# A change to a kernel

A Trainium2 kernel in raw Bass. Each change is traced through the code before it is run; then its result is given, and at the end why.

## The inputs

The reference program's inputs, by name, type and shape:

~~~text
x: float32 [8, 256, 128]
cond_1024: float32 [8, 128]
ctx_1024: float32 [8, 64, 128]
mask_BxS_bf0: bool [8, 256]
mask_BxS2_bf0: bool [8, 64]
L0_xcond_q_mu: float32 [1, 1, 128]
L0_xcond_q_logsig: float32 [1, 1, 128]
L0_xcond_lnkv_g: float32 [128]
L0_xcond_lnkv_b: float32 [128]
L0_xcond_lnq_g: float32 [128]
L0_xcond_lnq_b: float32 [128]
L0_xcond_lnm_g: float32 [128]
L0_xcond_lnm_b: float32 [128]
L0_xcond_lnp_g: float32 [128]
L0_xcond_lnp_b: float32 [128]
L0_xcond_wk: float32 [128, 128]
L0_xcond_bk: float32 [128]
L0_xcond_wv: float32 [128, 128]
L0_xcond_bv: float32 [128]
L0_xcond_wq: float32 [128, 128]
L0_xcond_bq: float32 [128]
L0_xcond_wu: float32 [128, 128]
L0_xcond_bu: float32 [128]
L0_xcond_w1: float32 [128, 128]
L0_xcond_b1: float32 [128]
L0_xcond_w2: float32 [128, 128]
L0_xcond_b2: float32 [128]
L0_ffn_Wq: float32 [128, 1024]
L0_ffn_bq: float32 [1024]
L0_ffn_Wk: float32 [128, 1024]
L0_ffn_bk: float32 [1024]
L0_ffn_Wv: float32 [128, 1024]
L0_ffn_bv: float32 [1024]
L0_ffn_Wr: float32 [128, 16]
L0_ffn_br: float32 [16]
L0_ffn_Wo: float32 [256, 128]
L0_ffn_bo: float32 [128]
L1_xcond_W_att: float32 [256, 128]
L1_xcond_V_att: float32 [128, 1]
L1_xcond_Wi: float32 [256, 384]
L1_xcond_Uh: float32 [128, 384]
L1_xcond_b: float32 [384]
L1_ffn_router_w: float32 [128, 8]
L1_ffn_w1: float32 [8, 128, 512]
L1_ffn_w2: float32 [8, 512, 128]
L2_xcond_n1_w: float32 [6, 256, 128]
L2_xcond_n1_b: float32 [6, 256]
L2_xcond_n2_w: float32 [6, 256, 128]
L2_xcond_n2_b: float32 [6, 256]
L2_xcond_n3_w: float32 [6, 256, 128]
L2_xcond_n3_b: float32 [6, 256]
L2_xcond_qkv_w: float32 [6, 384, 128]
L2_xcond_so_w: float32 [6, 128, 128]
L2_xcond_cq_w: float32 [6, 128, 128]
L2_xcond_ck_w: float32 [6, 128, 128]
L2_xcond_cv_w: float32 [6, 128, 128]
L2_xcond_co_w: float32 [6, 128, 128]
L2_xcond_f1_w: float32 [6, 512, 128]
L2_xcond_f1_b: float32 [6, 512]
L2_xcond_f2_w: float32 [6, 128, 512]
L2_xcond_f2_b: float32 [6, 128]
L2_ffn_w_qkv: float32 [128, 384]
L2_ffn_w_o: float32 [128, 128]
L2_ffn_g1: float32 [128]
L2_ffn_b1: float32 [128]
L2_ffn_wg: float32 [128, 8]
L2_ffn_w1: float32 [8, 128, 512]
L2_ffn_bb1: float32 [8, 512]
L2_ffn_w2: float32 [8, 512, 128]
L2_ffn_bb2: float32 [8, 128]
L2_ffn_g2: float32 [128]
L2_ffn_b2: float32 [128]
L3_xcond_attn1_wq: float32 [128, 1024]
L3_xcond_attn1_wk: float32 [128, 1024]
L3_xcond_attn1_wv: float32 [128, 1024]
L3_xcond_attn1_wo: float32 [1024, 128]
L3_xcond_attn1_bo: float32 [128]
L3_xcond_attn2_wq: float32 [128, 1024]
L3_xcond_attn2_wk: float32 [128, 1024]
L3_xcond_attn2_wv: float32 [128, 1024]
L3_xcond_attn2_wo: float32 [1024, 128]
L3_xcond_attn2_bo: float32 [128]
L3_xcond_ff_w1: float32 [128, 1024]
L3_xcond_ff_b1: float32 [1024]
L3_xcond_ff_w2: float32 [512, 128]
L3_xcond_ff_b2: float32 [128]
L3_xcond_norm1_w: float32 [128, 256]
L3_xcond_norm1_b: float32 [256]
L3_xcond_norm2_w: float32 [128, 256]
L3_xcond_norm2_b: float32 [256]
L3_xcond_norm3_w: float32 [128, 256]
L3_xcond_norm3_b: float32 [256]
L3_ffn_weight: float32 [128, 128]
~~~

## The kernel

This version passes the check below. Parts that the changes do not touch are left out, as marked.

~~~python
from contextlib import ExitStack, contextmanager
import numpy as np
import concourse.bass as bass
from concourse import mybir
ALU = mybir.AluOpType
ACT = mybir.ActivationFunctionType
AX = mybir.AxisListType
F32 = mybir.dt.float32
BF16 = mybir.dt.bfloat16
U8 = mybir.dt.uint8
U32 = mybir.dt.uint32
ds = bass.ds
P = 128
D = 128
B, S = 8, 256
C = 64
TILES = B * S // P
PAIRS = B // 2
PT = 4
PTOK = PT * P
H = 16
GROUP = 4
E, EF = 8, 4
EPS = 1e-5
HALVES = (slice(0, 64), slice(64, P))
# ... lines 26 to 36 left out
        sig = Signals(nc, ctx)
# ... lines 38 to 41 left out
        for first in runs:
# ... lines 43 to 48 left out
        self.engine, self.sem, self.n = engine, sem, 0
# ... lines 50 to 53 left out
def norm_vector(dve, sig, steps, tag, src, w, out, tiles=PT, rows=P):
    for t in range(tiles):
        last = dve.bn_stats(w["stats"][0:rows, t, :], src(t))
    steps.after(last)
    for t in range(tiles):
        last = dve.bn_aggr(w["mv"][0:rows, t, :], w["stats"][0:rows, t, :])
# ... lines 60 to 62 left out
        last = dve.tensor_scalar(out(t), src(t), w["mv"][0:rows, t, 0:1], w["rstd"][0:rows, t, :],
                                 ALU.subtract, ALU.mult)
    last.then_inc(sig[tag + "_normed"], 1)
    dve.wait_ge(sig[tag + "_normed"], 1)
def norm_pool(pool, sig, tag, w, tiles=PT, rows=P):
# ... lines 68 to 73 left out
def turn_tensor(pe, ident, bank, src, tiles=PT, rows=P, width=P):
    for t in range(tiles):
        last = pe.transpose(bank[0:width, t * rows:(t + 1) * rows], src(t), ident[0:rows, 0:rows])
# ... lines 77 to 79 left out
        "stats": sb(name + "_stats", [P, PT, 6]), "mv": sb(name + "_mv", [P, PT, 2]),
        "veps": sb(name + "_veps", [P, PT, 1]), "rstd": sb(name + "_rstd", [P, PT, 1]),
    }
def prob_cols(h, first, n=P):
# ... lines 84 to 87 left out
        self.tag, self.units, self.chunks, self.rounds = tag, units, chunks, rounds
# ... lines 89 to 92 left out
def attention_tensor(pe, sig, a, psum, m, probs, heads_out=None):
    tag = a.tag
    def max_scores(u, h):
        if h == 0 and u < a.copies:
            pe.wait_ge(sig[tag + "_bf_queries_ready"], u + 1)
        n = u * GROUP + h
        if n >= 2:
            pe.wait_ge(sig[tag + "_row_max_ready"], n - 1)
        for out, products in a.max_products(u, h):
            for i, (lhsT, rhs) in enumerate(products):
                last = pe.matmul(psum[:, n % 2, out], lhsT, rhs, start=i == 0, stop=i == len(products) - 1)
        last.then_inc(sig[tag + "_max_scores_ready"], 1)
# ... lines 105 to 160 left out
def attention_scalar(act, sig, a, psum, probs, heads_out=None):
# ... lines 162 to 182 left out
def attention_vector(dve, sig, a, psum, m, rsum, out, then=None):
    tag = a.tag
    def row_max(u):
        for h in range(GROUP):
            n = u * GROUP + h
            dve.wait_ge(sig[tag + "_max_scores_ready"], n + 1)
            scores = psum[:, n % 2, 0:a.groups * a.width].rearrange("p (g k) -> p g k", g=a.groups)
            dve.tensor_reduce(m[:, n * a.groups:(n + 1) * a.groups], scores, AX.X, ALU.max)\
               .then_inc(sig[tag + "_row_max_ready"], 1)
# ... lines 192 to 222 left out
    cos, sin = np.cos(ang).T, np.sin(ang).T
# ... lines 224 to 231 left out
    cos, sin = rope_tables()
# ... lines 233 to 242 left out
    keys = lambda table: np.concatenate([np.tile(table, (1, 2)), np.tile(table[:, :C], (1, 2))], 1)
    cos, sin = keys(cos), keys(sin)
# ... lines 245 to 253 left out
def slot_attention(nc, dram, X, psum, cst):
    with ExitStack() as ctx:
        def sb(name, shape, dt=F32):
            return ctx.enter_context(nc.sbuf_tensor("s0_" + name, shape, dt))
# ... lines 258 to 262 left out
        context = sb("context", [P, PAIRS, D])
        ones = sb("ones", [P, 1])
        stats, mv = sb("stats", [P, PAIRS, PT, 6]), sb("mv", [P, PAIRS, PT, 2])
# ... lines 266 to 269 left out
        kT, v = sb("kT", [P, PAIRS * P]), sb("v", [P, PAIRS, D])
        slots, sn, snT = sb("slots", [P, PAIRS, PT, D]), sb("sn", [P, PAIRS, PT, D]), sb("snT", [P, PAIRS, PTOK])
        qT, ex, attn = sb("qT", [P, PAIRS, PTOK]), sb("ex", [P, PAIRS, S]), sb("attn", [P, PAIRS, S])
# ... lines 273 to 275 left out
        hT = sb("hT", [P, PAIRS, PTOK])
# ... lines 277 to 517 left out
def top_heads(nc, dram, X, psum, cst):
    with ExitStack() as ctx:
        def sb(name, shape, dt=F32):
            return ctx.enter_context(nc.sbuf_tensor("h0_" + name, shape, dt))
# ... lines 522 to 524 left out
        n0, n1 = norm_buffers(sb, "n0"), norm_buffers(sb, "n1")
# ... lines 526 to 538 left out
        t2, tT = sb("t2", [P, 2, D]), sb("tT", [P, S])
        qT, kT = sb("qT", [P, 2, S]), sb("kT", [P, 2, S])
# ... lines 541 to 672 left out
                    norm_pool(pool, sig, "n1", n1, tiles=2)
# ... lines 674 to 681 left out
                    norm_vector(dve, sig, steps, "n1", xb, n1, lambda t: t2[:, t, :], tiles=2)
# ... lines 683 to 708 left out
def attentive_gru(nc, dram, X, psum, cst):
    with ExitStack() as ctx:
        def sb(name, shape, dt=F32):
            return ctx.enter_context(nc.sbuf_tensor("g1_" + name, shape, dt))
        wa = sb("wa", [P, 2, D])
# ... lines 714 to 721 left out
        stats, mv = sb("stats", [P, TILES, 6]), sb("mv", [P, TILES, 2])
# ... lines 723 to 733 left out
        gh, kept, tr, tz, u, u2, cand, omz, zh, part = (sb(n, [P, B]) for n in ("gh", "kept", "tr", "tz", "u", "u2", "cand", "omz", "zh", "part"))
# ... lines 735 to 980 left out
def switch_experts(nc, dram, X, psum, cst):
    with ExitStack() as ctx:
        def sb(name, shape, dt=F32):
            return ctx.enter_context(nc.sbuf_tensor("s1_" + name, shape, dt))
        sent = nc.dram_tensor("s1_sent", (E * CAP, D), F32, kind="Internal").ap()
        back = nc.dram_tensor("s1_back", (E * CAP, D), F32, kind="Internal").ap()
        wr, number, before, ones = sb("wr", [P, E]), sb("number", [P, E]), sb("before", [P, P]), sb("ones", [P, P])
# ... lines 988 to 990 left out
        XN = sb("xn", [P, TILES, D])
# ... lines 992 to 995 left out
        earlier = sb("earlier", [P, TILES, E])
        gate, expert = sb("gate", [P, TILES]), sb("expert", [P, TILES])
        place3, place = sb("place3", [P, TILES, E]), sb("place", [P, TILES])
        keep, slot, away = sb("keep", [P, TILES]), sb("slot", [P, TILES]), sb("away", [P, TILES])
# ... lines 1000 to 1156 left out
L2_FF = 4
OWN = 2 * GROUP
UNITS = OWN + GROUP
NARROW = {"head": 0, "spare": 4, "keep": 8, "unit": 10, "less": 12, "far": 14}
NARROW_COLS = 16
W_A = {"q": 0, "qs": 128, "k": 256, "ks": 384, "v": 512}
W_C = {"so": 0, "cq": 128, "cqs": 256, "ck": 384, "cks": 512, "cv": 640}
W_F = {"co": 0, "f1": 128, "f2": 640}
# ... lines 1165 to 1170 stand in the diff
    spare = np.stack([(q % 32 == L2_DH * ((j + 1) % GROUP)) for j in range(GROUP)], 1)
    unit = np.stack([spare[:, i] | spare[:, i + 2] for i in range(2)], 1)
    return np.concatenate([head, spare, ~unit, unit, -1.0 * ~unit, -NEG * unit], 1).astype(np.float32)
class Slot:
    def __init__(self, n, own=True, following=True, context=True, cross=True, ff=True):
        self.own, self.following, self.context, self.cross, self.ff = own, following, context, cross, ff
        self.pair, self.buf, self.layer = n % PAIRS, n % 2, n // PAIRS % 2
        self.next_pair, self.next_buf, self.next_layer = (n + 1) % PAIRS, (n + 1) % 2, (n + 1) // PAIRS % 2
        self.mid_pair, self.mid_layer = (n - 1) % PAIRS, (n - 1) // PAIRS % 2
        self.late_pair, self.late_layer = (n - 2) % PAIRS, (n - 2) // PAIRS % 2
class Unit:
    def __init__(self, i, slot, k, first_exp):
        self.i, self.slot, self.k = i, slot, k
        self.own = k < OWN
        self.b, self.j = divmod(k, GROUP) if self.own else (0, k - OWN)
        self.chunks = 2 if self.own else 1
        self.tiles, self.width = (2, S) if self.own else (PT, C)
        self.first_exp = first_exp
        self.spare = L2_DH * ((self.j + 1) % GROUP)
class Course:
    def __init__(self, slots):
        self.slots, self.units, self.at = slots, [], {}
        exps = 0
        for i, slot in enumerate(slots):
            for k in range(UNITS):
                if slot.own if k < OWN else slot.cross:
                    self.at[i, k] = len(self.units)
                    self.units.append(Unit(len(self.units), i, k, exps))
                    exps += self.units[-1].chunks
# ... lines 1200 to 1210 stand in the diff
                self.uses.append(("turn", u + 1, 0))
        self.place = {use: n for n, use in enumerate(self.uses)}
    def bank(self, use):
        return MAXIMA + self.place[use] % 2
    def before(self, i, what):
        return sum({"own": s.own, "following": s.following, "context": s.context, "cross": s.cross, "ff": s.ff}[what]
                   for s in self.slots[:i])
def dit_layers(nc, dram, X, psum, cst):
    with ExitStack() as ctx:
        def sb(name, shape, dt=F32):
            return ctx.enter_context(nc.sbuf_tensor("l2_" + name, shape, dt))
# ... lines 1222 to 1226 left out
        n1, n2, n3 = (norm_buffers(sb, n) for n in ("n1", "n2", "n3"))
# ... lines 1228 to 1230 left out
        with ExitStack() as first:
            def early(name, shape, dt=F32):
                return first.enter_context(nc.sbuf_tensor("l2_" + name, shape, dt))
# ... lines 1234 to 1298 left out
        xn = [sb(n, [P, PT, D]) for n in ("xn1", "xn2", "xn3")]
        xnT = [sb(n, [P, PTOK]) for n in ("xn1T", "xn2T", "xn3T")]
        t1, t2, tc1, tc2 = sb("t1", [P, PTOK]), sb("t2", [P, PTOK]), sb("tc1", [P, PTOK]), sb("tc2", [P, PTOK])
        tk1, tk2, far = sb("tk1", [P, 2 * C]), sb("tk2", [P, 2 * C]), sb("far", [P, PTOK])
        qT, kT = sb("qT", [P, 2, PTOK]), sb("kT", [P, PTOK])
        cqT, ckT = sb("cqT", [P, PTOK]), sb("ckT", [P, 2 * C])
        qmb, cqmb = sb("qmb", [P, 2, GROUP, PTOK], BF16), sb("cqmb", [P, GROUP, PTOK], BF16)
        keys, ckeys = sb("keys", [P, 2, 2, PTOK]), sb("ckeys", [P, 2, 2 * C])
        kb, ckb = sb("kb", [P, 2, 2, PTOK], BF16), sb("ckb", [P, 2, 2 * C], BF16)
        v, cv = sb("v", [P, 2, PT, H, 32]), sb("cv", [P, 2, H, 32])
        qm = sb("qm", [P, 2, PTOK])
# ... lines 1310 to 1314 left out
        co, coT = sb("co", [P, PT, D]), sb("coT", [P, PTOK])
        hT = sb("hT", [P, L2_FF, PTOK])
# ... lines 1317 to 1355 left out
        def wa(name, parity):
            return W[0][:, parity, W_A[name]:W_A[name] + P]
        def wc(name, parity):
            return W[1][:, parity, W_C[name]:W_C[name] + P]
        def wf(name, parity, i=0):
            return W[2][:, parity, W_F[name] + P * i:W_F[name] + P * i + P]
        def group(g):
            return slice(32 * g, 32 * g + 32)
# ... lines 1364 to 1367 left out
        def course(slots, layers=None):
            c = Course(slots)
            units, at, count = c.units, c.at, len(c.units)
            with engines_pass(nc) as (block, sig):
# ... lines 1372 to 1389 left out
                def weights(engine, landed, s, odd, even):
                    if layers is not None and s >= odd:
                        engine.wait_ge(sig[landed + ("_odd" if s < even else "_even")], 32)
                @block.tensor
                def _(pe):
                    shared = []
                    def shared_bank(*next_readers):
                        for name, n in shared:
                            pe.wait_ge(sig[name], n)
                        shared[:] = next_readers
# ... lines 1400 to 1410 left out
                    def max_scores(u, g):
                        if u >= count:
                            return
                        x = units[u]
                        s = slots[x.slot]
                        if g == 0:
                            if x.own:
                                done = c.before(x.slot, "following") - 1
                                if done >= 0 and x.b == 0:
                                    pe.wait_ge(sig["bf_queries_ready"], GROUP * done + x.j + 1)
                                    pe.wait_ge(sig["bf_keys_ready"], 2 * done + min(x.j + 1, 2))
                            else:
                                done = c.before(x.slot, "context")
                                pe.wait_ge(sig["cross_bf_queries_ready"], GROUP * done + x.j + 1)
                                pe.wait_ge(sig["cross_bf_keys_ready"], 2 * done + min(x.j + 1, 2))
                        bank = spare_bank(("max", u, g))
                        for t in range(x.tiles):
                            if x.own:
                                queries = qmb[group(g), s.buf, x.j, S * x.b + P * t:S * x.b + P * t + P]
                                far_keys = kb[group(g), s.buf, x.j % 2, S * x.b:S * x.b + S]
                            else:
                                queries = cqmb[group(g), x.j, P * t:P * t + P]
                                far_keys = ckb[group(g), x.j % 2, C * (t // 2):C * (t // 2) + C]
                            last = pe.matmul(psum[:, bank, x.width * t:x.width * (t + 1)], queries, far_keys,
                                             start=True, stop=True)
                        last.then_inc(sig["max_scores_ready"], 1)
                    def turn_max(u):
                        if u >= count:
                            return
                        x = units[u]
                        pe.wait_ge(sig["row_max_ready"], GROUP * (u + 1))
                        bank = spare_bank(("turn", u, 0))
                        for t in range(x.tiles):
                            maxima = m[:, x.j, t, :] if x.own else cm[:, x.j, t, :]
# ... lines 1445 to 1451 stand in the diff
                        if x.own:
                            done = c.before(x.slot, "following") - 1
                            if done >= 0 and x.k < 2:
# ... lines 1455 to 1475 stand in the diff
                        x = units[u]
                        s = slots[x.slot]
                        pe.wait_ge(sig["probs_ready"], x.first_exp + x.chunks)
                        if x.own:
                            done = c.before(x.slot, "following")
                            if done and x.k == 0:
                                pe.wait_ge(sig["v_taken"], done)
                        elif x.j == 0:
                            pe.wait_ge(sig["cross_v_taken"], c.before(x.slot, "context") + 1)
# ... lines 1485 to 1504 left out
                    def turn(src, name):
                        for t in range(PT):
                            last = pe.transpose(psum[:, SHARED, P * t:P * t + P], src[:, t, :], cst["ident"][:])
                        last.then_inc(sig[name], 1)
                    def whole(weight, src, name):
                        pe.matmul(psum[:, SHARED, :], weight, src, start=True, stop=True).then_inc(sig[name], 1)
                    def by_token(srcT, weight, name):
                        for t in range(PT):
# ... lines 1513 to 1523 stand in the diff
                            u = at.get((i, 0))
                            if i:
                                pe.wait_ge(sig["values_taken"], u if u is not None else count)
                            shared_bank(("coT_ready", nf + 1))
                            turn(co, "co_turned")
                        if k == 3 and s.context:
                            shared_bank(("query_sin_taken", nx + 1))
                            whole(wc("cqs", s.mid_layer), xnT[1][:], "cqs_projected")
                        if k == 4 and s.following:
                            pe.wait_ge(sig["n1_normed"], nn + 1)
                            shared_bank(("n1_modulated", 2 * (nn + 1)))
                            turn(xn[0], "n1_turned")
                        if k == 5 and s.following:
                            pe.wait_ge(sig["n1_modulated"], 2 * (nn + 1))
                            weights(pe, "w_next", i, 3, 7)
                            shared_bank(("q_cos_taken", nn + 1))
                            whole(wa("q", s.next_layer), xnT[0][:], "q_projected")
# ... lines 1541 to 1557 stand in the diff
                            turn(o, "o_turned")
                        if k == 11 and s.own:
                            weights(pe, "w_context", i, 4, 8)
                            pe.wait_ge(sig["oT_ready"], no + 1)
                            shared_bank(("so_added", no + 1))
                            by_token(oT, wc("so", s.layer), "so_projected")
                    def chain_late(s, i, k):
                        nf, nx, nn = (c.before(i, w) for w in ("ff", "context", "following"))
                        if k == 0 and s.context:
# ... lines 1567 to 1569 left out
                            context = ctxT[:, 2 * C * pair:2 * C * pair + 2 * C]
# ... lines 1571 to 1574 left out
                        if k == 1 and s.context:
                            pe.wait_ge(sig["n2_normed"], nx + 1)
                            shared_bank(("n2_modulated", 2 * (nx + 1)))
                            turn(xn[1], "n2_turned")
                        if k == 2 and s.context:
                            pe.wait_ge(sig["n2_modulated"], 2 * (nx + 1))
# ... lines 1581 to 1586 left out
                        if k == 5 and s.ff:
                            pe.wait_ge(sig["n3_normed"], nf + 1)
                            shared_bank(("n3_modulated", 2 * (nf + 1)))
                            turn(xn[2], "n3_turned")
                        if k == 6 and s.following:
# ... lines 1592 to 1608 stand in the diff
                                for g in range(GROUP):
                                    max_scores(0, g)
# ... lines 1611 to 1635 stand in the diff
                            if u + 1 == count:
                                turn_values(u - 1)
                                values(u)
                                turn_values(u)
                def root(pool, n, w, done):
                    pool.wait_ge(sig[n + "_var_ready"], done + 1)
                    pool.tensor_scalar(w["veps"][:], w["mv"][:, :, 1:2], EPS, 1.0, ALU.add, ALU.mult)\
                        .then_inc(sig[n + "_veps_ready"], 1)
                    pool.wait_ge(sig[n + "_veps_ready"], done + 1)
                    pool.tensor_tensor(w["rstd"][:], w["veps"][:], cst["mhalf"][:], ALU.pow).then_inc(sig[n + "_rstd_ready"], 1)
                @block.gpsimd
                def _(pool):
                    def far_keys(i, src, cols, rows, out, name, done):
# ... lines 1649 to 1653 left out
                        pool.wait_ge(sig[name], done)
                    far_keys.n = 0
                    for i, s in enumerate(slots):
                        nf, nx, nn = (c.before(i, w) for w in ("ff", "context", "following"))
                        if s.context:
                            root(pool, "n2", n2, nx)
                            pool.wait_ge(sig["ck_taken"], nx + 1)
                            pool.tensor_tensor(ckT[:], tk1[:], tk2[:], ALU.add).then_inc(sig["ckT_ready"], 1)
                            pool.wait_ge(sig["ckT_ready"], nx + 1)
# ... lines 1663 to 1667 left out
                        if s.context:
                            pool.wait_ge(sig["query_sin_taken"], nx + 1)
                            pool.tensor_tensor(cqT[:], tc1[:], tc2[:], ALU.add).then_inc(sig["cqT_ready"], 1)
# ... lines 1671 to 1679 left out
                            pool.tensor_tensor(qT[:, s.next_buf, :], t1[:], t2[:], ALU.add).then_inc(sig["qT_ready"], 1)
                            pool.wait_ge(sig["k_sin_taken"], nn + 1)
                            pool.tensor_tensor(kT[:], t1[:], t2[:], ALU.add).then_inc(sig["kT_ready"], 1)
# ... lines 1683 to 1687 left out
                def _(act):
# ... lines 1689 to 1707 left out
                    def modulate(n, part, parity, pair, done, dst):
                        act.wait_ge(sig[n + "_turned"], done + 1)
                        for b in range(2):
                            act.activation(dst[:, S * b:S * b + S], psum[:, SHARED, S * b:S * b + S], ACT.Identity,
                                           bias=shift(part, parity, pair, b), scale=gain(part, parity, pair, b))\
                                .then_inc(sig[n + "_modulated"], 1)
                    def lone_queries(src, dst, j, name):
                        act.activation(dst[:, j, :], src, ACT.Identity, bias=column("spare", j), scale=column("head", j))\
                            .then_inc(sig[name], 1)
                    def unit_keys(src, dst, i, name):
                        act.activation(dst[:, i, :], src, ACT.Identity, bias=column("unit", i), scale=column("keep", i))\
                            .then_inc(sig[name], 1)
                    def copy_turned(src_name, dst, name, done):
                        act.wait_ge(sig[src_name], done + 1)
                        act.copy(dst[:], psum[:, SHARED, :]).then_inc(sig[name], 1)
                    def gelus(s, done):
                        act.activation(warm[:, 2 * done + 1:2 * done + 2], cst["mhalf"][:, 0, :], ACT.Gelu)
                        for f in range(L2_FF):
                            act.wait_ge(sig["hidden_ready"], L2_FF * done + f + 1)
                            at_bias = 2 * B + f
# ... lines 1728 to 1795 stand in the diff
                def _(dve):
                    steps = Steps(dve, sig["vector_steps"])
                    def row_max(u, g):
                        if u >= count:
                            return
                        x = units[u]
                        dve.wait_ge(sig["max_scores_ready"], GROUP * u + g + 1)
                        place = (m if x.own else cm)[:, x.j, :, 32 * g + x.spare:32 * g + x.spare + 1].rearrange("p t a -> p (t a)")
                        dve.tensor_reduce(place, psum[:, c.bank(("max", u, g)), 0:x.tiles * x.width]
                                          .rearrange("p (t k) -> p t k", t=x.tiles), AX.X, ALU.min)\
                            .then_inc(sig["row_max_ready"], 1)
                    def place_max(u):
# ... lines 1808 to 1811 left out
                        if x.own:
                            if c.before(x.slot, "following") and x.k == 0:
                                dve.wait_ge(sig["qT_ready"], c.before(x.slot, "following"))
                            queries, cols = qT[:, s.buf, S * x.b:S * x.b + S], S
                        else:
                            if x.j == 0:
                                dve.wait_ge(sig["cqT_ready"], c.before(x.slot, "context") + 1)
# ... lines 1819 to 1823 left out
                    def turned(u):
                        tiles = units[u].tiles
# ... lines 1826 to 1842 left out
                    def stats(n, w, pair):
                        for t in range(PT):
                            last = dve.bn_stats(w["stats"][:, t, :], Y[:, PT * pair + t, :])
                        steps.after(last)
                        for t in range(PT):
                            last = dve.bn_aggr(w["mv"][:, t, :], w["stats"][:, t, :])
                        last.then_inc(sig[n + "_var_ready"], 1)
                    def apply(n, w, pair, done, dst):
                        dve.wait_ge(sig[n + "_rstd_ready"], done + 1)
                        for t in range(PT):
                            last = dve.tensor_scalar(dst[:, t, :], Y[:, PT * pair + t, :], w["mv"][:, t, 0:1],
                                                     w["rstd"][:, t, :], ALU.subtract, ALU.mult)
                        last.then_inc(sig[n + "_normed"], 1)
                    def rotated(projected, done, table, first, cols, dst, name=None):
                        dve.wait_ge(sig[projected], done + 1)
                        last = dve.tensor_tensor(dst[:], psum[:, SHARED, first:first + cols], cst[table](cols), ALU.mult)
                        if name:
                            last.then_inc(sig[name], 1)
                    def residual(projected, pair, name, done):
                        dve.wait_ge(sig[projected], done + 1)
                        dve.tensor_tensor(tokens(pair), tokens(pair), by_tile(SHARED), ALU.add).then_inc(sig[name], 1)
                        dve.wait_ge(sig[name], done + 1)
                    def chain_early(s, i, k):
                        nf, nx, nn = (c.before(i, w) for w in ("ff", "context", "following"))
                        if k == 0 and s.context:
                            stats("n2", n2, s.mid_pair)
                        if k == 1 and s.context:
                            apply("n2", n2, s.mid_pair, nx, xn[1])
# ... lines 1871 to 1903 stand in the diff
                        for k in range(UNITS):
                            u = at.get((i, k))
                            if u is None:
                                chain_early(s, i, k)
                                chain_late(s, i, k)
                                continue
                            if u == 0:
                                for g in range(GROUP):
                                    row_max(0, g)
# ... lines 1913 to 1923 stand in the diff
                            if u + 1 == count:
                                invert_sums(u - 1)
                                normalise(u - 1)
                                invert_sums(u)
# ... lines 1928 to 1938 left out
def top2_block(nc, dram, X, psum, cst):
    with ExitStack() as ctx:
        def sb(name, shape, dt=F32):
            return ctx.enter_context(nc.sbuf_tensor("f2_" + name, shape, dt))
# ... lines 1943 to 1951 left out
        n0, n1, n2 = (norm_buffers(sb, n) for n in ("n0", "n1", "n2"))
# ... lines 1953 to 1956 left out
        qT, kT = sb("qT", [P, PTOK]), sb("kT", [P, 2, PTOK])
        qm, qmb = sb("qm", [P, 2 * GROUP, PTOK]), sb("qmb", [P, 2 * GROUP, PTOK], BF16)
# ... lines 1959 to 1965 left out
        hm, hT = sb("hm", [P, PT, D]), sb("hT", [P, PTOK])
# ... lines 1967 to 1992 left out
        with nc.Fori(0, PAIRS) as pair:
# ... lines 1994 to 2018 left out
            with engines_pass(nc) as (block, sig):
# ... lines 2020 to 2094 left out
                def _(dve):
# ... lines 2096 to 2101 left out
                    def tiles(bank):
# ... lines 2103 to 2105 left out
                    dve.tensor_copy(qT[:], psum[:, 2, :]).then_inc(sig["qT_ready"], 1)
# ... lines 2107 to 2162 left out
def glu_block(nc, dram, X, psum, cst):
    with ExitStack() as ctx:
        def sb(name, shape, dt=F32):
            return ctx.enter_context(nc.sbuf_tensor("l3_" + name, shape, dt))
# ... lines 2167 to 2178 left out
        n0, n1, n2, n3 = (norm_buffers(sb, n) for n in ("n0", "n1", "n2", "n3"))
# ... lines 2180 to 2182 left out
        xn = sb("xn", [P, PT, D])
        xnT = sb("xnT", [P, PTOK])
        qT, kT = sb("qT", [P, L3_CH, PTOK]), sb("kT", [P, L3_CH, PTOK])
# ... lines 2186 to 2193 left out
        hT = kT[:, 0:L3_FF, :]
# ... lines 2195 to 2333 left out
                    def modulate(n, i):
                        act.wait_ge(sig[n + "_turned"], 1)
                        for b in range(2):
                            act.activation(xnT[:, S * b:S * b + S], psum[:, 7, S * b:S * b + S], ACT.Identity,
                                           bias=shift(i, b), scale=gain(i, b)).then_inc(sig[n + "_modulated"], 1)
# ... lines 2339 to 2375 left out
                    def residual(n, bank, i):
                        steps.after(dve.tensor_tensor(Y[:], Y[:], rows_b[:, i, :].unsqueeze(1).to_broadcast([P, PT, D]),
                                                      ALU.add))
                        dve.wait_ge(sig[n], 1)
                        steps.after(dve.tensor_tensor(Y[:], Y[:], psum[:, bank, :].rearrange("p (t d) -> p t d", t=PT),
                                                      ALU.add))
# ... lines 2382 to 2403 left out
def ternary_linear(nc, dram, X, psum, cst):
    with ExitStack() as ctx:
        def sb(name, shape, dt=F32):
            return ctx.enter_context(nc.sbuf_tensor("t3_" + name, shape, dt))
# ... lines 2408 to 2414 left out
        q, qT = sb("q", [P, PT, D]), sb("qT", [P, PTOK])
# ... lines 2416 to 2495 left out
def program(nc, dram, phases=None):
    with ExitStack() as ctx:
        def sb(name, shape, dt=F32):
            return ctx.enter_context(nc.sbuf_tensor(name, shape, dt))
        X = sb("x_tokens", [P, TILES, D])
        psum = ctx.enter_context(nc.psum_tensor("psum", [P, 8, 512], F32))
        ident, neg_ident, ident_bf = sb("ident", [P, P]), sb("neg_ident", [P, P], BF16), sb("ident_bf", [P, P], BF16)
        cos, sin = sb("cos", [P, PTOK + 2 * C]), sb("sin", [P, PTOK + 2 * C])
# ... lines 2504 to 2570 left out
    f2 = turned(a["L2_xcond_f2_w"]).reshape(L2_LAYERS, L2_FF, P, D).transpose(0, 2, 1, 3).reshape(L2_LAYERS, P, L2_FF * D)
# ... lines 2572 to 2604 left out
~~~

## The check

Each version is built for the chip and then run in the instruction-level simulator with its race detector on. The run must end, and the outputs must be finite and agree with the reference within bounds. A version can fail by a data race, a semaphore race, a deadlock, NaN or inf, wrong values, a read of memory that it has not written, or a refusal by the build. The simulator fills memory that was never written with NaN and refuses most reads of bytes that still belong to an earlier tile.

## Change 1, to the kernel above

~~~diff
--- before.py
+++ after.py
@@ -1165,6 +1165,7 @@
 W_ENDS = (0, 640, 1408, 2560)
 LAYER_ENDS = (0, 2 * B, 4 * B, 6 * B + L2_FF + D)
 VALUES, MAXIMA, SHARED = 4, 5, 7
+FF_PLACE = 7
 def narrow_columns():
     q = np.arange(P)
     head = np.stack([(q // L2_DH % GROUP == j) for j in range(GROUP)], 1)
@@ -1200,11 +1201,9 @@
         self.uses = [("max", 0, g) for g in range(GROUP)] + [("max", 1, 0), ("turn", 0, 0)]
         for u in range(len(self.units) + 2):
             if u + 1 < len(self.units):
-                self.uses.append(("max", u + 1, 1))
+                self.uses += [("max", u + 1, g) for g in range(1, GROUP)]
             if u >= 2:
                 self.uses.append(("values", u - 2, 0))
-            if u + 1 < len(self.units):
-                self.uses += [("max", u + 1, 2), ("max", u + 1, 3)]
             if u + 2 < len(self.units):
                 self.uses.append(("max", u + 2, 0))
             if u + 1 < len(self.units):
@@ -1445,7 +1444,7 @@
                             last = pe.matmul(psum[:, bank, P * t:P * t + P], maxima, cst["ident_bf"][:],
                                              start=True, stop=True)
                         last.then_inc(sig["max_turned"], 1)
-                    def scores(u):
+                    def wait_scores(u):
                         x = units[u]
                         s = slots[x.slot]
                         pe.wait_ge(sig["queries_ready"], u + 1)
@@ -1455,21 +1454,25 @@
                                 pe.wait_ge(sig["keys_ready"], 2 * done + x.j + 1)
                         elif x.j < 2:
                             pe.wait_ge(sig["cross_keys_ready"], 2 * c.before(x.slot, "context") + x.j + 1)
-                        if not x.own and x.j == 0 and s.ff:
+                        if x.k == FF_PLACE and s.ff:
                             pe.wait_ge(sig["gelu_ready"], L2_FF * (c.before(x.slot, "ff") + 1))
                         if x.first_exp:
                             pe.wait_ge(sig["probs_ready"], x.first_exp)
-                        for chunk in range(x.chunks):
-                            for g in range(GROUP):
-                                if x.own:
-                                    last = pe.matmul(psum[:, g, S * chunk:S * chunk + S],
-                                                     keys[group(g), s.buf, x.j % 2, S * x.b + P * chunk:S * x.b + P * chunk + P],
-                                                     qm[group(g), u % 2, 0:S], start=True, stop=True)
-                                else:
-                                    for b in range(2):
-                                        last = pe.matmul(psum[HALVES[b], g, 0:S], ckeys[group(g), x.j % 2, C * b:C * b + C],
-                                                         qm[group(g), u % 2, S * b:S * b + S], start=True, stop=True)
-                        last.then_inc(sig["scores_ready"], 1)
+                    def scores(u, part):
+                        x = units[u]
+                        s = slots[x.slot]
+                        if part == 0:
+                            wait_scores(u)
+                        for g in range(GROUP):
+                            if x.own:
+                                last = pe.matmul(psum[:, g, S * part:S * part + S],
+                                                 keys[group(g), s.buf, x.j % 2, S * x.b + P * part:S * x.b + P * part + P],
+                                                 qm[group(g), u % 2, 0:S], start=True, stop=True)
+                            else:
+                                last = pe.matmul(psum[HALVES[part], g, 0:S], ckeys[group(g), x.j % 2, C * part:C * part + C],
+                                                 qm[group(g), u % 2, S * part:S * part + S], start=True, stop=True)
+                        if part == 1:
+                            last.then_inc(sig["scores_ready"], 1)
                     def values(u):
                         if not 0 <= u < count:
                             return
@@ -1513,11 +1516,17 @@
                             last = pe.matmul(psum[:, SHARED, P * t:P * t + P], srcT[:, P * t:P * t + P], weight,
                                              start=True, stop=True)
                         last.then_inc(sig[name], 1)
-                    def hidden(s, i, first, done):
+                    def hidden(s, i, first):
                         if i == 0 and first:
                             pe.wait_ge(sig["probs_ready"], first)
                         pe.matmul(psum[:, i, :], wf("f1", s.late_layer, i), xnT[2][:], start=True, stop=True)\
                             .then_inc(sig["hidden_ready"], 1)
+                    def half_ff(s, tiles):
+                        for t in tiles:
+                            for f in range(L2_FF):
+                                last = pe.matmul(psum[:, SHARED, P * t:P * t + P], hT[:, f, P * t:P * t + P],
+                                                 wf("f2", s.late_layer, f), start=f == 0, stop=f == L2_FF - 1)
+                        return last
                     def chain_early(s, i, k):
                         nf, nx, nn, no = (c.before(i, w) for w in ("ff", "context", "following", "own"))
                         if k == 2 and s.ff:
@@ -1541,17 +1550,13 @@
                         if k == 6 and s.following:
                             shared_bank(("q_sin_taken", nn + 1))
                             whole(wa("qs", s.next_layer), xnT[0][:], "qs_projected")
-                        if k == 7 and s.following:
-                            shared_bank(("k_sin_taken", nn + 1))
-                            whole(wa("ks", s.next_layer), xnT[0][:], "ks_projected")
+                        if k == 8 and s.following:
+                            shared_bank(("v_taken", nn + 1))
+                            by_token(xnT[0], wa("v", s.next_layer), "v_projected")
                         if k == 9 and s.ff:
                             pe.wait_ge(sig["gelu_ready"], L2_FF * (nf + 1))
                             shared_bank(("ff_added", nf + 1))
-                            for t in range(PT):
-                                for f in range(L2_FF):
-                                    last = pe.matmul(psum[:, SHARED, P * t:P * t + P], hT[:, f, P * t:P * t + P],
-                                                     wf("f2", s.late_layer, f), start=f == 0, stop=f == L2_FF - 1)
-                            last.then_inc(sig["ff_projected"], 1)
+                            half_ff(s, (0, 1))
                         if k == 10 and s.own:
                             pe.wait_ge(sig["values_taken"], at[i, 0] + OWN)
                             shared_bank(("oT_ready", no + 1))
@@ -1592,17 +1597,19 @@
                             shared_bank(("k_cos_taken", nn + 1))
                             whole(wa("k", s.next_layer), xnT[0][:], "k_projected")
                         if k == 7 and s.following:
-                            shared_bank(("v_taken", nn + 1))
-                            by_token(xnT[0], wa("v", s.next_layer), "v_projected")
+                            shared_bank(("k_sin_taken", nn + 1))
+                            whole(wa("ks", s.next_layer), xnT[0][:], "ks_projected")
+                        if k == 9 and s.ff:
+                            half_ff(s, (2, 3)).then_inc(sig["ff_projected"], 1)
                     for i, s in enumerate(slots):
                         for k in range(UNITS):
                             u = at.get((i, k))
                             if u is None:
                                 chain_early(s, i, k)
-                                if k == 8 and s.ff:
+                                if k == FF_PLACE and s.ff:
                                     pe.wait_ge(sig["n3_modulated"], 2 * (c.before(i, "ff") + 1))
                                     for f in range(L2_FF):
-                                        hidden(s, f, c.units[-1].first_exp + c.units[-1].chunks if i else 0, 0)
+                                        hidden(s, f, c.units[-1].first_exp + c.units[-1].chunks if i else 0)
                                 chain_late(s, i, k)
                                 continue
                             if u == 0:
@@ -1611,25 +1618,28 @@
                                 max_scores(1, 0)
                                 turn_max(0)
                             max_scores(u + 1, 1)
-                            if k == 8 and s.ff:
+                            if k == FF_PLACE and s.ff:
                                 pe.wait_ge(sig["n3_modulated"], 2 * (c.before(i, "ff") + 1))
-                                hidden(s, 0, units[u].first_exp, 0)
-                                hidden(s, 1, 0, 0)
+                                hidden(s, 0, units[u].first_exp)
+                                hidden(s, 1, 0)
+                                max_scores(u + 1, 2)
+                                hidden(s, 2, 0)
+                                max_scores(u + 1, 3)
+                                hidden(s, 3, 0)
                                 turn_values(u - 2)
                                 values(u - 1)
+                                max_scores(u + 2, 0)
+                                chain_late(s, i, k)
+                                scores(u, 0)
+                                scores(u, 1)
+                            else:
+                                scores(u, 0)
                                 max_scores(u + 1, 2)
-                                hidden(s, 2, 0, 0)
-                                hidden(s, 3, 0, 0)
+                                scores(u, 1)
                                 max_scores(u + 1, 3)
-                                max_scores(u + 2, 0)
-                                scores(u)
-                            else:
-                                scores(u)
+                                chain_early(s, i, k)
                                 turn_values(u - 2)
                                 values(u - 1)
-                                max_scores(u + 1, 2)
-                                chain_early(s, i, k)
-                                max_scores(u + 1, 3)
                                 max_scores(u + 2, 0)
                                 chain_late(s, i, k)
                             turn_max(u + 1)
@@ -1728,68 +1738,69 @@
                             act.activation(hT[:, f, :], psum[:, f, :], ACT.Gelu,
                                            bias=const[2][:, s.late_layer, at_bias:at_bias + 1]).then_inc(sig["gelu_ready"], 1)
                         act.activation(warm[:, 2 * done + 2:2 * done + 3], cst["mhalf"][:, 0, :], ACT.Exp)
-                    def chain_early(s, i, k):
-                        nf, nx, nn = (c.before(i, w) for w in ("ff", "context", "following"))
-                        if k == 1 and s.context:
+                    def own_query(s, j):
+                        lone_queries(qT[:, s.next_buf, :], qmb[:, s.next_buf], j, "bf_queries_ready")
+                    def own_key(s, i):
+                        unit_keys(kT[:], keys[:, s.next_buf], i, "keys_ready")
+                    def chain(s, i, k):
+                        nf, nx, nn, no = (c.before(i, w) for w in ("ff", "context", "following", "own"))
+                        if k == 0 and s.context:
                             act.wait_ge(sig["context_projected"], nx + 1)
                             for b, r in enumerate(HALVES):
                                 last = act.copy(cv[r, b, :, 0:L2_DH],
                                                 psum[r, SHARED, 2 * P:3 * P].rearrange("p (h e) -> p h e", e=L2_DH))
                             last.then_inc(sig["cross_v_taken"], 1)
-                        if k == 2 and s.context:
+                        if k == 1 and s.context:
                             weights(act, "w_context", i, 5, 9)
                             modulate("n2", 1, s.mid_layer, s.mid_pair, nx, xnT[1])
-                        if k == 4 and s.context:
-                            act.wait_ge(sig["cqT_ready"], nx + 1)
-                            lone_queries(cqT[:], cqmb, 0, "cross_bf_queries_ready")
-                            lone_queries(cqT[:], cqmb, 1, "cross_bf_queries_ready")
-                        if k == 5 and s.context:
-                            lone_queries(cqT[:], cqmb, 2, "cross_bf_queries_ready")
-                            lone_queries(cqT[:], cqmb, 3, "cross_bf_queries_ready")
-                        if k == 6 and s.ff:
-                            weights(act, "w_ff", i, 6, 10)
-                            modulate("n3", 2, s.late_layer, s.late_pair, nf, xnT[2])
-                        if k == 7 and s.following:
-                            act.wait_ge(sig["qT_ready"], nn + 1)
-                            lone_queries(qT[:, s.next_buf, :], qmb[:, s.next_buf], 0, "bf_queries_ready")
-                            lone_queries(qT[:, s.next_buf, :], qmb[:, s.next_buf], 1, "bf_queries_ready")
-                        if k == 9 and s.following:
-                            act.wait_ge(sig["kT_ready"], nn + 1)
-                            unit_keys(kT[:], keys[:, s.next_buf], 0, "keys_ready")
-                        if k == 10 and s.following:
-                            unit_keys(kT[:], keys[:, s.next_buf], 1, "keys_ready")
-                    def chain_late(s, i, k):
-                        nf, nx, nn, no = (c.before(i, w) for w in ("ff", "context", "following", "own"))
+                        if k == 2 and s.ff:
+                            copy_turned("co_turned", coT, "coT_ready", nf)
                         if k == 2 and s.context:
                             act.wait_ge(sig["ckT_ready"], nx + 1)
                             unit_keys(ckT[:], ckeys, 0, "cross_keys_ready")
                             unit_keys(ckT[:], ckeys, 1, "cross_keys_ready")
-                        if k == 2 and s.ff:
-                            copy_turned("co_turned", coT, "coT_ready", nf)
                         if k == 4 and s.following:
                             weights(act, "w_next", i, 3, 7)
                             modulate("n1", 0, s.next_layer, s.next_pair, nn, xnT[0])
-                        if k == 7 and s.following:
-                            lone_queries(qT[:, s.next_buf, :], qmb[:, s.next_buf], 2, "bf_queries_ready")
-                            lone_queries(qT[:, s.next_buf, :], qmb[:, s.next_buf], 3, "bf_queries_ready")
+                        if k == 4 and s.context:
+                            act.wait_ge(sig["cqT_ready"], nx + 1)
+                            lone_queries(cqT[:], cqmb, 0, "cross_bf_queries_ready")
+                        if k == 5 and s.context:
+                            lone_queries(cqT[:], cqmb, 1, "cross_bf_queries_ready")
+                        if k == 5 and s.ff:
+                            weights(act, "w_ff", i, 6, 10)
+                            modulate("n3", 2, s.late_layer, s.late_pair, nf, xnT[2])
+                        if k == 6 and s.context:
+                            lone_queries(cqT[:], cqmb, 2, "cross_bf_queries_ready")
+                            lone_queries(cqT[:], cqmb, 3, "cross_bf_queries_ready")
                         if k == 8 and s.following:
                             act.wait_ge(sig["v_projected"], nn + 1)
                             act.copy(v[:, s.next_buf, :, :, 0:L2_DH],
                                      psum[:, SHARED, :].rearrange("p (t h e) -> p t h e", t=PT, h=H)).then_inc(sig["v_taken"], 1)
+                            act.wait_ge(sig["qT_ready"], nn + 1)
+                            own_query(s, 0)
+                        if k == 9 and s.following:
+                            act.wait_ge(sig["kT_ready"], nn + 1)
+                            own_query(s, 1)
+                            own_key(s, 0)
                         if k == 10 and s.own:
                             copy_turned("o_turned", oT, "oT_ready", no)
+                        if k == 10 and s.following:
+                            own_query(s, 2)
+                        if k == 11 and s.following:
+                            own_key(s, 1)
+                            own_query(s, 3)
                     act.activation(warm[:, 0:1], cst["mhalf"][:, 0, :], ACT.Exp)
                     for i, s in enumerate(slots):
                         for k in range(UNITS):
                             u = at.get((i, k))
-                            chain_early(s, i, k)
-                            if k == 8 and s.ff:
+                            if k == FF_PLACE and s.ff:
                                 gelus(s, c.before(i, "ff"))
                             if u is not None:
                                 for chunk in range(units[u].chunks):
                                     exponentials(u, chunk)
                                 copy_values(u - 1)
-                            chain_late(s, i, k)
+                            chain(s, i, k)
                             if u is not None and u + 1 == count:
                                 copy_values(u)
                 @block.vector
@@ -1871,33 +1882,34 @@
                             dve.wait_ge(sig["cross_v_taken"], nx + 1)
                             rotated("context_projected", nx, "cos", 0, 2 * C, tk1)
                             rotated("context_projected", nx, "sin", P, 2 * C, tk2, "ck_taken")
-                        if k == 2 and s.following:
-                            stats("n1", n1, s.next_pair)
                         if k == 3 and s.context:
                             rotated("cq_projected", nx, "cos", 0, PTOK, tc1, "query_cos_taken")
                         if k == 3 and s.following:
                             apply("n1", n1, s.next_pair, nn, xn[0])
                         if k == 4 and s.ff:
                             residual("co_projected", s.late_pair, "co_added", nf)
-                            stats("n3", n3, s.late_pair)
+                        if k == 5 and s.ff:
+                            apply("n3", n3, s.late_pair, nf, xn[2])
                         if k == 7 and s.following:
                             dve.wait_ge(sig["qT_ready"], nn + 1)
                             rotated("k_projected", nn, "cos", 0, PTOK, t1, "k_cos_taken")
+                        if k == 8 and s.following:
+                            rotated("ks_projected", nn, "sin", 0, PTOK, t2, "k_sin_taken")
+                        if k == 10 and s.ff:
+                            dve.wait_ge(sig["f2b_added"], nf + 1)
+                            residual("ff_projected", s.late_pair, "ff_added", nf)
                     def chain_late(s, i, k):
                         nf, nx, nn, no = (c.before(i, w) for w in ("ff", "context", "following", "own"))
+                        if k == 2 and s.following:
+                            stats("n1", n1, s.next_pair)
                         if k == 3 and s.context:
                             rotated("cqs_projected", nx, "sin", 0, PTOK, tc2, "query_sin_taken")
                         if k == 4 and s.ff:
-                            apply("n3", n3, s.late_pair, nf, xn[2])
+                            stats("n3", n3, s.late_pair)
                         if k == 5 and s.following:
                             rotated("q_projected", nn, "cos", 0, PTOK, t1, "q_cos_taken")
                         if k == 6 and s.following:
                             rotated("qs_projected", nn, "sin", 0, PTOK, t2, "q_sin_taken")
-                        if k == 7 and s.following:
-                            rotated("ks_projected", nn, "sin", 0, PTOK, t2, "k_sin_taken")
-                        if k == 9 and s.ff:
-                            dve.wait_ge(sig["f2b_added"], nf + 1)
-                            residual("ff_projected", s.late_pair, "ff_added", nf)
                         if k == 11 and s.own:
                             residual("so_projected", s.pair, "so_added", no)
                     for i, s in enumerate(slots):
@@ -1913,11 +1925,11 @@
                                 row_max(1, 0)
                                 place_max(0)
                             row_max(u + 1, 1)
+                            chain_early(s, i, k)
+                            row_max(u + 1, 2)
+                            row_max(u + 1, 3)
                             invert_sums(u - 2)
-                            row_max(u + 1, 2)
                             normalise(u - 2)
-                            chain_early(s, i, k)
-                            row_max(u + 1, 3)
                             chain_late(s, i, k)
                             row_max(u + 2, 0)
                             place_max(u + 1)
~~~

### Trace

1. Hunks in order.
 - `FF_PLACE = 7` is new; the hidden layer of the feed-forward and its gelu move from place 8 to place 7.
 - `Course.uses` (banks 5 and 6): `max 1, 2, 3` now precede `values`.
 - `scores` splits into `wait_scores` and two parts on banks 0 to 3. The `gelu_ready` wait moves from `not x.own and x.j == 0` to `x.k == FF_PLACE`.
 - `hidden` loses an unused argument, and `half_ff` splits the second product on `SHARED` (bank 7).
 - PE chains: `ks` goes to late 7, `v` to early 8, the second product to early and late 9.
 - PE unit loop is reordered.
 - ACT has one `chain` after the exponentials.
 - DVE: `stats` n1 and n3 go to late, `apply` n3 to early 5, `ks` to early 8, `ff_added` to early 10; `chain_early` moves ahead of `row_max(u + 1, 2)`.

2. Bank order on 5 and 6. Unit u lists max(u+1,1), max(u+1,2), max(u+1,3), values(u-2), max(u+2,0), turn(u+1). The else branch calls `max_scores` 1, 2, 3, then `turn_values(u - 2)`, `max_scores(u + 2, 0)`, `turn_max(u + 1)`. The FF branch interleaves `hidden` but keeps that order. DVE reads 1, then 2 and 3, then normalises u-2, then reads (u+2,0). The lists agree.

3. Does DVE `chain_early` before `row_max(u + 1, 2)` deadlock? `turn_values(u - 2)` takes the bank of max(u+1,2), so it waits for that `row_max`. DVE `chain_early` may therefore need only PE work issued before `turn_values`. At k=3 it needs cq, from PE late 2; at k=4 co, at the latest PE early 4; at k=7 `k_projected`, PE late 6; at k=8 `ks_projected`, PE late 7; at k=10 `ff_projected`, PE late 9. PE `chain_early` itself stands before `turn_values`. No cycle arises here.

4. `SHARED` hand-over. k_projected (late 6), ks (late 7, waits `k_cos_taken` from DVE early 7), v (early 8, waits `k_sin_taken` from DVE early 8), half product (early 9, waits `v_taken` from ACT chain 8), o (early 10, waits `ff_added` from DVE early 10). At k=10 PE has already issued max(u+1,1), all that DVE needs before its early chain. `half_ff(s, (2, 3))` starts fresh groups on columns 256 to 511 while groups 0 and 1 are closed, so clearing the bank's written-bits loses no sum; the Trainium skill says that clear leaves data intact.

5. t1 and t2: `dve.wait_ge(sig["qT_ready"], nn + 1)` still precedes the k write of t1, and the ks write of t2 comes later in DVE order. The kT sum still waits `k_sin_taken`. No overwrite appears.

6. ACT delays. `own_query` 0, 1, 2, 3 now run at 8, 9, 10, 11. Next slot's unit 0 is scored from PE k=10 (`max_scores(u + 2, 0)`) and needs query 0; unit 1 from k=11 needs query 1; units 2 and 3 come from the next slot's k=0 and k=1. Cross queries 0 to 3 land at 4, 5, 6, 6 and are first needed from PE k=6, 7, 8, 9. Keys at 9 and 11 are needed at the next slot's k=0 and k=1. All arrive first.

7. `cv` is now written at ACT chain 0, after `copy_values(u - 1)`, which follows the previous slot's last `values`. With units at k=0 the order holds.

8. Own slot with ff, k=7: `hidden(s, 0, units[u].first_exp)` waits for earlier exponentials to leave banks 0 to 3. ACT runs `gelus` before `exponentials(u, ...)`. `scores(u, 0)` calls `wait_scores`, where `x.k == FF_PLACE` waits `gelu_ready`. Closed for such a slot.

9. What of a slot without own units but with cross and ff? Its units are k = 8 to 11, so at k=7 `u is None`. PE runs the None branch: waits `n3_modulated`, then writes `psum[:, i, :]` for banks 0 to 3. Before, ff sat at 8, where u existed, and the cross unit with j=0 waited `gelu_ready`. Now unit k=8 fails `x.k == FF_PLACE`, and no unit of that slot waits for gelu before its scores.

10. Must such a slot exist? In `Slot`, the cross pair is n-1 and the ff pair n-2. When own work ends, the first drain slot has cross for the last pair and ff for the one before, with own false. The constructing lines are left out, but these offsets call for it unless it is split. Which index could it have? At k=2 with i > 0 and no unit 0, PE waits `values_taken` to reach `count`, which would include this slot's own cross units; that would hang the passing version. So it stands at i = 0 of a final pass, where `if i:` skips the wait.

11. Run that slot. At k=7, `... if i else 0` gives first = 0, so `hidden` writes banks 0 to 3 without a probs wait. ACT at k=7 starts four Gelu reads of banks 0 to 3. At k=8, u = 0: PE issues the maxima, turn, then `wait_scores(0)`: `queries_ready` 1, `cross_keys_ready` 1 (ACT k=2, before the gelus), and `if x.first_exp:` is false at 0. Then `psum[HALVES[part], g, 0:S]` overwrites banks 0 to 3.

12. Does another signal order them? Cross queries and cross keys finish on ACT at k=6 or earlier. The lines around `queries_ready` are partly left out; its visible chain is maxima, turn and `place_max` on DVE, which needs nothing ACT does after the gelus. ACT's next act after the gelus is exponentials(0), itself waiting for these scores. PE's `gelu_ready` wait at k=9 is too late. The write and the read share bank and quadrant; the Trainium skill calls that a PSUM collision.

13. For i > 0 such a slot would instead wait in the None branch for `probs_ready` of its own later units and hang, but step 10 excludes it. The final ff-only slot waits for all exponentials already issued, so it is sound.

14. Weighing. Order, banks and hand-overs hold for full slots. The drain slot, inferred from the pair offsets, loses its only gelu wait, leaving PE score writes to banks 0 to 3 unordered against ACT's Gelu reads. The forecast is a data race; the remaining doubt is the unseen slot list.

Verdict before the run: it fails with a data race (chance of passing: 30 in 100).

### Result

The version failed with a data race.

~~~text
PsumBankConflict: PSUM bank conflict (core 0): PE WRITE(psum) and the earlier Activation READ(psum) both use PSUM bank 0, partitions 0-31, and nothing orders them: the earlier instruction is Activation instruction #3456 and engine PE is only synchronized with Activation instructions through #3452.
Prior Instruction I-20278 : ACT Activation wait:S[hidden_ready]>=1 out=[dt.float32@l2_hT_set:[[2048, 128], [1, 512]]] in=[dt.float32@psum_set:[[4096, 128], [1, 512]], dt.float32@l2_constf_set+164:[[296, 128], [1, 1]], 1, 0] func=ActivationFunctionType.Gelu  update:S[gelu_ready]++1
Current Instruction I-19989 :  PE Matmult wait:S[cross_keys_ready]>=1 out=[dt.float32@psum_set:[[4096, 64], [1, 256]]] in=[dt.float32@l2_qm_set:[[1024, 32], [1, 256]], dt.float32@l2_ckeys_set:[[256, 32], [1, 64]]] start_tensor_calc=True stop_tensor_calc=True tile_size=(32, 64) tile_position=(0, 0) 
~~~

## Trying a fix

Steps 9 to 12 found this. The Matmult waiting on `cross_keys_ready` for 1 writes bank 0 as `scores(u, 0)`; Gelu #3456, waiting on `hidden_ready` for 1, reads it; PE knows Activation only through #3452. The first cross unit needs the `gelu_ready` wait when its slot has no own units.

~~~diff
--- before.py
+++ after.py
@@ -1455,5 +1455,5 @@
                         elif x.j < 2:
                             pe.wait_ge(sig["cross_keys_ready"], 2 * c.before(x.slot, "context") + x.j + 1)
-                        if x.k == FF_PLACE and s.ff:
+                        if x.k == (FF_PLACE if s.own else OWN) and s.ff:
                             pe.wait_ge(sig["gelu_ready"], L2_FF * (c.before(x.slot, "ff") + 1))
                         if x.first_exp:
~~~

Slots with own units keep the wait at place 7. A slot with only cross units now waits at place 8 for all four gelus before its scores touch banks 0 to 3. PE has issued the four hidden products at place 7, and ACT runs the gelus before those exponentials, so no cycle arises. The remaining risk is a second fault in the reordered chains, in lines left out, that the conflict hid. Chance of passing: 82 in 100.

The patched version passed the check.

The pass confirms that making the first cross unit wait for the gelus, where a slot has no own units, closes the conflict; it was not run on a chip. This cures the fault. `scores(u, 0)` writes all four banks, so a count of four gelus is no excess, and the moves of the change stay. The wait could also follow the `hidden` loop in the None branch, but would then hold back the first maxima too.

## Why change 1 failed

A TensorE write and a ScalarE read of one PSUM bank and quadrant need an order between them; the rule comes from the message and agrees with the Trainium skill's PSUM page, by which such a meeting is a collision and the read can return wrong data. Before the change the hidden layer sat at k=8, and `if not x.own and x.j == 0 and s.ff:` made the first cross unit wait. On a chip the results could be wrong whenever the two overlap, or when the scores replace hidden values first.

The trace in hindsight. The forecast was right, and steps 9 to 12 decided it. Step 14 overstates in saying that the slot loses its only gelu wait: PE still waits `gelu_ready` at k=9, which is too late, as step 12 says.

Step 10 inferred the slot from the `Slot` offsets, because the lines that build the slot list are left out. The count of 1 in both waits of the message fits its claim of i = 0 in a pass. Step 12 relied on partly hidden `queries_ready` lines; the message settles that nothing orders the pair. Step 7 leaned on the hidden body of `copy_values`, and part of step 3 on the hidden place of `co_projected`. The patched version keeps both arrangements and passes, so neither fails the check.

To carry over. When a stage that borrows PSUM banks moves to another place in a schedule, follow its release wait through the partial slots too: a wait keyed to that place disappears wherever no unit exists there, and some wait or other order must still stand between the stage's last read and the next write of those banks.
